# A change to a kernel

A Trainium2 kernel in raw Bass. Each change is traced through the code before it is run; then its result is given, and at the end why.

## The inputs

From the reference program:

~~~python
kernel_name = 'mk_dlrm_tower_d1_rec_r8_f79c23'
~~~

The reference program's inputs, by name, type and shape:

~~~text
r_dense_features: float32 [2048, 128]
ids: int32 [2048, 26]
tbl_0: float32 [1000, 128]
tbl_1: float32 [12500, 128]
tbl_2: float32 [1000, 128]
tbl_3: float32 [125000, 128]
tbl_4: float32 [1250, 128]
tbl_5: float32 [1000, 128]
tbl_6: float32 [12500, 128]
tbl_7: float32 [12500, 128]
tbl_8: float32 [1000, 128]
tbl_9: float32 [1250, 128]
tbl_10: float32 [1250, 128]
tbl_11: float32 [1000, 128]
tbl_12: float32 [1000, 128]
tbl_13: float32 [1250, 128]
tbl_14: float32 [12500, 128]
tbl_15: float32 [1000, 128]
tbl_16: float32 [12500, 128]
tbl_17: float32 [1000, 128]
tbl_18: float32 [12500, 128]
tbl_19: float32 [12500, 128]
tbl_20: float32 [1000, 128]
tbl_21: float32 [1000, 128]
tbl_22: float32 [1250, 128]
tbl_23: float32 [1000, 128]
tbl_24: float32 [1250, 128]
tbl_25: float32 [1000, 128]
W_top1: float32 [607, 512]
b_top1: float32 [512]
W_top2: float32 [512, 256]
b_top2: float32 [256]
W_top3: float32 [256, 1]
~~~

## The kernel

This version passes the check below. Lines that stand in the diff are not repeated here, as marked.

~~~python
import numpy as np
import concourse.bass as bass
from concourse import mybir
from contextlib import ExitStack
BATCH, DIM, TABLES = 2048, 128, 26
VOCAB = [1000, 12500, 1000, 125000, 1250, 1000, 12500, 12500, 1000, 1250, 1250, 1000, 1000, 1250,
         12500, 1000, 12500, 1000, 12500, 12500, 1000, 1000, 1250, 1000, 1250, 1000]
FEATURES = TABLES + 1
PAIRS = FEATURES * (FEATURES - 1) // 2
HIDDEN1, HIDDEN2 = 512, 256
BLOCK_LOOKUPS = [11] * 4
LOOKUPS, FEWEST = max(BLOCK_LOOKUPS), min(BLOCK_LOOKUPS)
LOOKED_UP = [t for t in range(TABLES) if VOCAB[t] == 1000][:LOOKUPS]
ORDER = [t + 1 for t in LOOKED_UP] + [t + 1 for t in range(TABLES) if t not in LOOKED_UP] + [0]
GATHERED = [f - 1 for f in ORDER[FEWEST:-1]]
SIDE = FEATURES - 1
BAND = 5
BLOCK = 512
def pair_list():
    pairs = []
    for r0 in range(0, SIDE - 1, BAND):
        pairs += [(r, s) for r in range(r0, r0 + BAND) for s in range(r0 + BAND - 1, SIDE)]
    pairs.append((SIDE - 1, SIDE - 1))
    for i in range(BAND - 1):
        pairs += [(r0 + i, s) for r0 in range(0, SIDE - 1, BAND) for s in range(r0 + i, r0 + BAND - 1)]
    return pairs
def pair_rows():
    rows = []
    for r, s in pair_list():
        a, b = sorted((ORDER[r], ORDER[s + 1]))
        rows.append(DIM + a * FEATURES - a * (a + 1) // 2 + (b - a - 1))
    assert len(set(rows)) == PAIRS
    return rows
def dlrm_tower(nc, dense, ids_gathered, ids_looked_up, tables, w1_dense, w1_pairs, b1, w2, b2, w3, out):
    fp32, fp32r = mybir.dt.float32, mybir.dt.float32r
    i32, i16, u32 = mybir.dt.int32, mybir.dt.int16, mybir.dt.uint32
    ALU, ACT = mybir.AluOpType, mybir.ActivationFunctionType
    TILE = 128
    TILES = BATCH // TILE
    BLOCKS = BATCH // BLOCK
    IN_BLOCK = BLOCK // TILE
    def grouped(features):
        n = -(-len(features) // 4)
        return [features[len(features) * e // n:len(features) * (e + 1) // n] for e in range(n)]
# ... lines 45 to 62 stand in the diff
        timed.append((time, len(timed), step))
    FIRST, LENGTH, GROUP_TIME = 98.0, 94.0, 5.0
    def begins(b):
        return 3.0 if b == 0 else 3.0 + FIRST + LENGTH * (b - 1)
    def ends(b):
        return begins(b) + (FIRST if b == 0 else LENGTH)
    def look_time(k, h):
# ... lines 70 to 76 stand in the diff
    for i in range(LOOKUPS):
        at(-20 + i, "load", i)
        at(-8 + 0.1 * i if i < 2 else look_time(i - 2, 1) - 0.1, "high", i)
        at(-7 + 0.1 * i if i < 2 else look_time(i - 2, 1) + 0.1, "low", i)
# ... lines 81 to 90 stand in the diff
        at(look_time(k, 1) + 0.01, "look_out", k)
    for t in range(TILES):
        for e in range(len(GROUP[t])):
            at(embed_time(t, e), "embed", t, e)
        before = GROUP_NO[t, len(GROUP[t]) - 1] - ROW_SLOTS
        at(embed_time(*GROUP_USES[before]) + 0.1 if before >= 0 else -3, "drow", t)
    for b in range(BLOCKS):
        first = b * IN_BLOCK
        last_rows = embed_time(first + IN_BLOCK - 1, len(GROUP[first]) - 1)
        at(last_rows - 3.0, "gram", first)
        at(last_rows + 0.4, "turn", first)
        at(last_rows + 0.5, "gram", first + 1)
        at(last_rows + 4.4, "gram", first + 2)
        at(last_rows + 4.5, "turn", first + 1)
        at(last_rows + 4.6, "pairs", first)
        at(last_rows + 8.5, "gram", first + 3)
        at(last_rows + 8.6, "turn", first + 2)
        at(last_rows + 8.7, "pairs", first + 1)
        at(last_rows + 12.7, "turn", first + 3)
        at(last_rows + 12.8, "pairs", first + 2)
        at(last_rows + 16.9, "pairs", first + 3)
# ... lines 112 to 126 stand in the diff
    last_step, through = [None] * EMB_BANKS, list(range(-EMB_BANKS, 0))
    for now, s in enumerate(STEPS):
        if s[0] in ("embed", "z") or (s[0] == "look" and s[2] == 0):
            i = through.index(min(through))
            emb_bank_of[s], emb_before[s] = i, last_step[i]
            last_step[i] = s
            through[i] = STEP_NO["look_out", s[1]] if s[0] == "look" else now
    placed = {s: i + 1 for i, s in enumerate(s for s in STEPS if s[0] in ("embed", "look_out"))}
    for b in range(1, BLOCKS):
        t = b * IN_BLOCK
        assert STEP_NO["l1", b - 1, 3] < STEP_NO["embed", t, len(GROUP[t]) - 1]
    ctx = ExitStack()
    with ctx:
        def sb(name, shape, dt=fp32):
            return ctx.enter_context(nc.sbuf_tensor(name, shape, dt))
        def sem(name):
            return ctx.enter_context(nc.semaphore(name))
        ident = sb("ident", [128, 128])
# ... lines 145 to 174 stand in the diff
        b2_sb = sb("b2_sb", [128, N2])
        row_number = sb("row_number", [128, CHUNKS])
        row_number_i = sb("row_number_i", [128, CHUNKS], i32)
        y_rows = sb("y_rows", [1, BLOCK])
        mix_ps, emb_ps = (ctx.enter_context(nc.psum_tensor(name, [128, 512 * GRAM_BANKS], fp32))
                          for name in ("mix_ps", "emb_ps"))
        gram_ps = [mix_ps, emb_ps]
        first_ids_in, ids_in = sem("first_ids_in"), sem("ids_in")
        rows_in = [sem(f"rows_in{s}") for s in range(ROW_SLOTS)]
        dense_in = [sem(f"dense_in{s}") for s in range(2)]
        raw_in = [sem(f"raw_in{i}") for i in range(LOOKUPS)]
        lids_in = [sem(f"lids_in{s}") for s in range(LIDS)]
        weights_in = sem("weights_in")
        y_out = sem("y_out")
        zeroed, const_ready = sem("zeroed"), sem("const_ready")
        hot_used = sem("hot_used")
# ... lines 191 to 216 stand in the diff
                engine.wait_ge(semaphore, count)
        def run(parts):
            for what, *n in STEPS:
                if what in parts:
                    parts[what](*n)
        def emb_bank(use):
            i = emb_bank_of[use]
            return emb_ps[:, 512 * i:512 * i + 512]
        def layer_bank(n):
            return mix_ps[:, 512 * n:512 * n + 512]
        def odd_before(step):
            return max([t + 1 for t in range(1, TILES, 2) if STEP_NO["gram", t] < STEP_NO[step]], default=0)
        def wait_emb_bank(engine, use):
            before = emb_before[use]
            if before is None or odd_before(before) < odd_before(use):
                wait(engine, turn_done, odd_before(use))
# ... lines 233 to 249 stand in the diff
                sp.dma_start(raw[:, i, 1, :], tables[LOOKED_UP[i]].rearrange("(p c) d -> p (c d)", c=CHUNKS)) \
                    .then_inc(raw_in[i], 16)
                if i == 2:
                    sp.dma_start(gather_ids[:, 1:TILES, :], ids_gathered[:, 1:TILES, :]).then_inc(ids_in, 16)
            def load_lids(k):
                wait(sp, hot_ready, CHUNKS * (k - LIDS + 1))
                b, i = LOOKS[k]
                sp.dma_start(lids[:, k % LIDS, :],
                             ids_looked_up[i:i + 1, b * BLOCK:(b + 1) * BLOCK].to_broadcast([128, BLOCK])) \
                    .then_inc(lids_in[k % LIDS], 16)
            def drow(t):
                use = GROUP_NO[t, len(GROUP[t]) - 1]
                wait(sp, embeds_done, use - ROW_SLOTS + 1)
# ... lines 263 to 275 stand in the diff
            sp.dma_start(gather_ids[:, 0, :], ids_gathered[:, 0, :]).then_inc(first_ids_in, 16)
            run({"load": load, "lids": load_lids, "drow": drow, "weights_load": weights_load})
        @block.gpsimd
        def _(pool):
            pool.memset(ident[:, :], 0.0).then_inc(zeroed, 1)
            pool.iota(row_number_i[:, :], pattern=[[1, CHUNKS]], base=0, channel_multiplier=CHUNKS) \
                .then_inc(zeroed, 1)
            pool.wait_ge(zeroed, 2)
            pool.affine_select(out=ident[:, :], in_=ident[:, :], compare_op=ALU.not_equal, fill=1.0,
                               base=0, pattern=[[-1, 128]], channel_multiplier=1).then_inc(const_ready, 1)
            pool.tensor_copy(row_number[:, :], row_number_i[:, :]).then_inc(const_ready, 1)
            pool.wait_ge(first_ids_in, 16)
            for t in range(TILES):
                if t == 1:
                    pool.wait_ge(ids_in, 16)
                if t % IN_BLOCK == 0:
                    wait(pool, grams_done, t)
                for e, group in enumerate(GROUP[t]):
                    use = GROUP_NO[t, e]
                    wait(pool, embeds_done, use - ROW_SLOTS + 1)
                    for q, f in enumerate(group):
                        if f < FEATURES - 1:
                            g = f - FEWEST
                            pool.indirect_dma_start(
                                out=rows[:, use % ROW_SLOTS, q, :], out_offset=None, in_=tables[GATHERED[g]],
                                in_offset=bass.IndirectOffsetOnAxis(ap=gather_ids[:, t, g:g + 1], axis=0),
                            ).then_inc(rows_in[use % ROW_SLOTS], 16)
        def rows_landed(use):
            return 16 * sum(len([f for f in GROUP[t][e] if f < FEATURES - 1])
                            for t, e in GROUP_USES[use % ROW_SLOTS:use + 1:ROW_SLOTS])
        @block.tensor
        def _(pe):
            def look(k, h):
                use, i = ("look", k, 0), LOOKS[k][1]
                bank = emb_bank(use)
                if h == 0:
                    wait_emb_bank(pe, use)
                    if k < LOOKUPS:
                        pe.wait_ge(table_low, k + 1)
                for c in range(h * CHUNKS // 2, (h + 1) * CHUNKS // 2):
                    n = k * CHUNKS + c
                    pe.wait_ge(hot_ready, n + 1)
                    cols = slice(DIM * c, DIM * c + DIM)
                    pe.matmul(bank[:, :], table_hl[:, i, 0, cols], hot[:, n % HOTS, :], start=(c == 0), stop=False)
                    pe.matmul(bank[:, :], table_hl[:, i, 1, cols], hot[:, n % HOTS, :],
                              start=False, stop=(c == CHUNKS - 1)).then_inc(hot_used, 1)
            def embed(t, e):
                use, n = ("embed", t, e), GROUP_NO[t, e]
                pe.wait_ge(rows_in[n % ROW_SLOTS], rows_landed(n))
                if e == len(GROUP[t]) - 1:
                    pe.wait_ge(dense_in[t % 2], 16 * (t // 2 + 1))
                wait_emb_bank(pe, use)
                for q in range(len(GROUP[t][e])):
                    last = pe.transpose(emb_bank(use)[:, 128 * q:128 * q + 128], rows[:, n % ROW_SLOTS, q, :], ident[:, :])
                last.then_inc(embeds_done, 1)
            def gram(t):
                b = t // IN_BLOCK
                pe.wait_ge(emb_placed, max(
                    [placed["look_out", k] for k in range(len(LOOKS)) if LOOKS[k][0] == b] +
                    [placed["embed", t, e] for e in range(len(GROUP[t]))]))
                wait(pe, turn_done, t - 1)
                if t % IN_BLOCK == 0 and b > 0:
                    pe.wait_ge(y_ready, b)
# ... lines 339 to 345 stand in the diff
                        col = 512 * (q // IN_BANK) + 2 * SIDE * (q % IN_BANK)
                        last = pe.matmul(gram_ps[t % 2][64 * g:64 * g + 64, col:col + 2 * SIDE],
                                         emb[:, at_pair + 1:at_pair + 65],
                                         bass.AP(emb, at_pair, [[EMB_WIDE, 128], [SECOND, 2], [1, SIDE]]),
                                         start=True, stop=True)
                last.then_inc(grams_done, 1)
            def z(b, c):
                use = ("z", b, c)
                if c == 0:
                    pe.wait_ge(pairs_done, (b + 1) * IN_BLOCK)
                wait_emb_bank(pe, use)
                for t in range(IN_BLOCK):
                    last = pe.transpose(emb_bank(use)[0:KCH[c], TILE * t:TILE * t + TILE],
                                        pairs[:, t, 128 * c:128 * c + KCH[c]], ident[:, :])
# ... lines 360 to 396 stand in the diff
                    last = pe.matmul(layer_bank(2)[0:1, :], w3_sb[:, m:m + 1], h2[:, m, :], start=(m == 0), stop=(m == N2 - 1))
                last.then_inc(l3_full, 1)
            pe.wait_ge(const_ready, 2)
            pe.wait_ge(gaps_zeroed, 2)
            for _ in range(WARM_UP):
                pe.matmul(mix_ps[:, 0:128], ident[:, :], ident[:, :], start=True, stop=True)
            run({"look": look, "embed": embed, "gram": gram, "z": z, "l1": l1, "l2": l2, "l3": l3})
        @block.scalar
        def _(act):
            def high(i):
                act.wait_ge(raw_in[i], 16)
                act.activation(table_hl[:, i, 0, :], raw[:, i, 1, :], ACT.Copy).then_inc(table_high, 1)
            def look_out(k):
                b, i = LOOKS[k]
                act.wait_ge(hot_used, CHUNKS * (k + 1))
                bank = emb_bank(("look", k, 0))
                act.activation(bass.AP(emb, i, [[EMB_WIDE, 128], [PAIR_WIDE, BLOCK // 2], [SECOND, 2]]),
                               bank.rearrange("p (u e) -> p u e", e=2), ACT.Copy).then_inc(emb_placed, 1)
            def embed(t, e):
                use = ("embed", t, e)
# ... lines 417 to 466 stand in the diff
                wait(act, y_out, 16 * b)
                act.activation(y_rows[:, :].rearrange("p (g q e) -> p g q e", q=32, e=2),
                               layer_bank(2)[0:1, :].rearrange("p (g e q) -> p g q e", e=2, q=32),
# ... lines 470 to 486 stand in the diff
            def low(i):
                dve.wait_ge(table_high, i + 1)
                dve.tensor_tensor(table_hl[:, i, 1, :], raw[:, i, 1, :], table_hl[:, i, 0, :].bitcast(fp32),
                                  ALU.subtract).then_inc(table_low, 1)
# ... lines 491 to 552 stand in the diff
    ids = np.asarray(inputs["ids"])
    w1 = np.asarray(inputs["W_top1"])
    low_ids = np.ascontiguousarray(ids[:, LOOKED_UP].T).view(np.int16)[:, 0::2]
    arrays = {
        "dense": np.ascontiguousarray(inputs["r_dense_features"]),
        "ids_gathered": np.ascontiguousarray(ids[:, GATHERED].reshape(-1, 128, len(GATHERED)).transpose(1, 0, 2)),
        "ids_looked_up": np.ascontiguousarray(low_ids),
        "w1_dense": np.ascontiguousarray(np.concatenate([w1[:DIM], w1[DIM + PAIRS:]])),
        "w1_pairs": np.ascontiguousarray(w1[pair_rows()]),
        "b1": np.ascontiguousarray(np.asarray(inputs["b_top1"]).reshape(-1, 128).T),
        "w2": np.ascontiguousarray(inputs["W_top2"]),
        "b2": np.ascontiguousarray(np.asarray(inputs["b_top2"]).reshape(-1, 128).T),
        "w3": np.ascontiguousarray(np.asarray(inputs["W_top3"]).reshape(-1, 128).T),
    }
    for t in range(TABLES):
        table = np.asarray(inputs[f"tbl_{t}"])
        fill = 1024 - VOCAB[t] if t in LOOKED_UP else 0
        arrays[f"table{t}"] = np.ascontiguousarray(np.pad(table, ((0, fill), (0, 0))))
    nc = bacc.Bacc("TRN2", target_bir_lowering=False, num_devices=1, dynamic_dma_scratch_size=4096)
    ap = {name: nc.dram_tensor(name, a.shape, mybir.dt.from_np(a.dtype), kind="ExternalInput").ap()
          for name, a in arrays.items()}
    out = nc.dram_tensor("y", (BATCH, 1), mybir.dt.float32, kind="ExternalOutput").ap()
    dlrm_tower(nc, ap["dense"], ap["ids_gathered"], ap["ids_looked_up"],
               [ap[f"table{t}"] for t in range(TABLES)], ap["w1_dense"], ap["w1_pairs"],
               ap["b1"], ap["w2"], ap["b2"], ap["w3"], out)
    return run_bass_kernel_spmd(nc, [arrays], core_ids=[0]).results[0]["y"]
~~~

## The check

Each version is built for the chip and then run in the instruction-level simulator with its race detector on. The run must end, and the outputs must be finite and agree with the reference within bounds. A version can fail by a data race, a semaphore race, a deadlock, NaN or inf, wrong values, a read of memory that it has not written, or a refusal by the build. The simulator fills memory that was never written with NaN and refuses most reads of bytes that still belong to an earlier tile.

## Change 1, to the kernel above

~~~diff
--- before.py
+++ after.py
@@ -45,18 +45,16 @@
     GROUP = [grouped(list(range(BLOCK_LOOKUPS[t // IN_BLOCK], FEATURES))) for t in range(TILES)]
     GROUP_USES = [(t, e) for t in range(TILES) for e in range(len(GROUP[t]))]
     GROUP_NO = {use: n for n, use in enumerate(GROUP_USES)}
-    ROW_SLOTS = 5
+    ROW_SLOTS = 8
     WARM_UP = 22
     CHUNKS = 8
     GRAM_BANKS, IN_BANK = 4, 8
     SECOND, PAIR_WIDE = 32, 59
     KCH = [128, 128, PAIRS - 256, DIM]
     N1, N2 = HIDDEN1 // 128, HIDDEN2 // 128
-    HOTS = 6
-    LIDS = 2
+    HOTS = 10
+    LIDS = 3
     EMB_BANKS = 4
-    Z_SLOTS = H1_SLOTS = 2
-    PAIR_SLOTS = 4
     LOOKS = [(b, i) for b in range(BLOCKS) for i in range(BLOCK_LOOKUPS[b])]
     timed = []
     def at(time, *step):
@@ -70,7 +68,7 @@
         b, i = LOOKS[k]
         if b == 0:
             return 9.0 + 5.3 * (i + h / 2)
-        return begins(b) + 9.6 + 5.6 * (i + h / 2)
+        return begins(b) + 4.8 + 5.8 * (i + h / 2)
     def embed_time(t, e):
         g = GROUP_NO[t, e] - GROUP_NO[t // IN_BLOCK * IN_BLOCK, 0]
         return begins(t // IN_BLOCK) + GROUP_TIME * (g + 1) + 2.9
@@ -81,10 +79,7 @@
     at(-5, "weights_load")
     for k in range(len(LOOKS)):
         at(look_time(k - LIDS, 1) + 2.0 if k >= LIDS else -30 + k, "lids", k)
-        if k and LOOKS[k][1] == 0:
-            at(begins(LOOKS[k][0]) + 7.0, "hots", k, 0)
-        else:
-            at(look_time(k - 1, 1) + 0.02 if k else -6.5, "hots", k, 0)
+        at(max(look_time(k - 1, 1) + 0.02, begins(LOOKS[k][0]) + 4.0) if k else -6.5, "hots", k, 0)
         at(look_time(k, 0) + 0.02 if k else -6.4, "hots", k, 1)
         for h in range(2):
             at(look_time(k, h), "look", k, h)
@@ -112,15 +107,14 @@
         after = ends(b)
         at(after + 0.1, "l1", b, 3)
         for c in range(3):
-            at(after + 6.5 + 0.1 * c, "z", b, c)
-            at(after + 8.5 + 3.0 * c, "l1", b, c)
+            at(after + 5.0 + 0.1 * c, "z", b, c)
+            at(after + 6.5 + 4.0 * c, "l1", b, c)
         for n in range(N1):
-            at(after + (15.0 + 0.7 * n if n < H1_SLOTS else 19.6 + 2.2 * (n - H1_SLOTS)), "h1", b, n)
-            at(after + 19.5 + 2.2 * n, "l2", b, n)
-        at(after + 27.5, "h2", b)
-        at(after + 28.5, "l3", b)
-    for j in range(6):
-        at(58 + 2 * j, "weights", j)
+            at(after + 16.0 + 1.0 * n, "h1", b, n)
+            at(after + 18.6 + 1.8 * n, "l2", b, n)
+        at(after + 25.5, "h2", b)
+        at(after + 27.0, "l3", b)
+    at(58, "weights")
     STEPS = [step for _, _, step in sorted(timed)]
     STEP_NO = {step: i for i, step in enumerate(STEPS)}
     emb_bank_of, emb_before = {}, {}
@@ -145,30 +139,22 @@
         EMB_WIDE = BLOCK // 2 * PAIR_WIDE + 8
         emb = sb("emb", [128, EMB_WIDE])
         room_at = nc.sbuf_base
-        room = sb("room", [128, 2 * (H1_SLOTS + Z_SLOTS) * BLOCK])
-        h1h = nc.alloc_sbuf_tensor_at("h1h", [128, H1_SLOTS, BLOCK], fp32r, offset=room_at)
-        h1l = nc.alloc_sbuf_tensor_at("h1l", [128, H1_SLOTS, BLOCK], fp32r, offset=room_at + H1_SLOTS * BLOCK * 4)
-        z_at = room_at + 2 * H1_SLOTS * BLOCK * 4
-        zh = nc.alloc_sbuf_tensor_at("zh", [128, Z_SLOTS, BLOCK], fp32r, offset=z_at)
-        zl = nc.alloc_sbuf_tensor_at("zl", [128, Z_SLOTS, BLOCK], fp32r, offset=z_at + Z_SLOTS * BLOCK * 4)
-        h2 = nc.alloc_sbuf_tensor_at("h2", [128, N2, BLOCK], fp32, offset=z_at)
-        w1_stage = nc.alloc_sbuf_tensor_at("w1_stage", [128, 5, HIDDEN1], fp32, offset=room_at)
-        w2_stage = nc.alloc_sbuf_tensor_at("w2_stage", [128, N1, HIDDEN2], fp32, offset=room_at + 5 * HIDDEN1 * 4)
+        room = sb("room", [128, 2 * SIDE * 32 + N1 * BLOCK])
+        turned = nc.alloc_sbuf_tensor_at("turned", [128, 2, SIDE, 32], fp32, offset=room_at)
+        z_x = nc.alloc_sbuf_tensor_at("z_x", [128, 3, BLOCK], fp32, offset=room_at)
+        h2 = nc.alloc_sbuf_tensor_at("h2", [128, N2, BLOCK], fp32, offset=room_at)
+        h1_at = room_at + 2 * SIDE * 32 * 4
+        pairs = nc.alloc_sbuf_tensor_at("pairs", [128, IN_BLOCK, PAIRS], fp32, offset=h1_at)
+        h1_x = nc.alloc_sbuf_tensor_at("h1_x", [128, N1, BLOCK], fp32, offset=h1_at)
+        w1_stage = nc.alloc_sbuf_tensor_at("w1_stage", [128, HIDDEN1], fp32, offset=h1_at)
         table_at = nc.sbuf_base
         table_hl = sb("table_hl", [128, LOOKUPS, 2, CHUNKS * DIM], fp32r)
         raw = nc.alloc_sbuf_tensor_at("raw", [128, LOOKUPS, 2, CHUNKS * DIM], fp32, offset=table_at)
         rows = sb("rows", [128, ROW_SLOTS, 4, DIM])
-        hot_at = nc.sbuf_base
         hot = sb("hot", [128, HOTS, BLOCK], fp32r)
-        turned = nc.alloc_sbuf_tensor_at("turned", [128, 2, SIDE, 32], fp32, offset=hot_at)
-        pairs = nc.alloc_sbuf_tensor_at("pairs", [128, PAIR_SLOTS, PAIRS], fp32, offset=hot_at + 2 * SIDE * 32 * 4)
         lids = sb("lids", [128, LIDS, BLOCK], i16)
-        dense_h = sb("dense_h", [128, BLOCK], fp32r)
-        dense_l = sb("dense_l", [128, BLOCK], fp32r)
-        w1h = sb("w1h", [128, 4, HIDDEN1], fp32r)
-        w1l = sb("w1l", [128, 4, HIDDEN1], fp32r)
-        w2h = sb("w2h", [128, N1, HIDDEN2], fp32r)
-        w2l = sb("w2l", [128, N1, HIDDEN2], fp32r)
+        w1_sb = sb("w1_sb", [128, 4, HIDDEN1])
+        w2_sb = sb("w2_sb", [128, N1, HIDDEN2])
         gather_ids = sb("gather_ids", [128, TILES, len(GATHERED)], i32)
         w3_sb = sb("w3_sb", [128, N2])
         b1_sb = sb("b1_sb", [128, N1])
@@ -191,26 +177,21 @@
         embeds_done = sem("embeds_done")
         grams_done = sem("grams_done")
         z_full = sem("z_full")
-        l1_done, h1_full = sem("l1_done"), sem("h1_full")
+        dense_used, h1_full = sem("dense_used"), sem("h1_full")
         l2_done = sem("l2_done")
         l3_full = sem("l3_full")
         table_high = sem("table_high")
         emb_placed = sem("emb_placed")
         pairs_done = sem("pairs_done")
-        z_high = sem("z_high")
-        h1_high = sem("h1_high")
+        z_ready = sem("z_ready")
+        h1_ready = sem("h1_ready")
         h2_ready = sem("h2_ready")
         y_ready = sem("y_ready")
-        w_high = sem("w_high")
-        stage_zeroed, w1_sum = sem("stage_zeroed"), sem("w1_sum")
+        w1_sum = sem("w1_sum")
         gaps_zeroed = sem("gaps_zeroed")
         table_low = sem("table_low")
         hot_ready = sem("hot_ready")
         turn_done = sem("turn_done")
-        dense_low = sem("dense_low")
-        z_low = sem("z_low")
-        h1_low = sem("h1_low")
-        w_low = sem("w_low")
         block = ctx.enter_context(nc.Block())
         def wait(engine, semaphore, count):
             if count > 0:
@@ -233,17 +214,10 @@
             elif before[0] == "look":
                 engine.wait_ge(emb_placed, placed["look_out", before[1]])
             elif before[0] == "z":
-                engine.wait_ge(z_low, 3 * before[1] + before[2] + 1)
-            elif before[2] == len(GROUP[before[1]]) - 1:
-                engine.wait_ge(dense_low, before[1] + 1)
+                engine.wait_ge(z_ready, 3 * before[1] + before[2] + 1)
             else:
                 engine.wait_ge(emb_placed, placed[before])
-        def dense_part(dense_x, t):
-            return dense_x[:, t % IN_BLOCK * TILE:t % IN_BLOCK * TILE + TILE]
-        def by_turn(x):
-            return x.rearrange("p (g e q) -> p g q e", g=2, e=2)
-        def by_number(x):
-            return x.rearrange("p (g q e) -> p g q e", g=2, e=2)
+        dense_part = bass.AP(emb, FEATURES - 1, [[EMB_WIDE, 128], [32 * PAIR_WIDE, BLOCK // 64], [SECOND, 2], [PAIR_WIDE, 32]])
         @block.sync
         def _(sp):
             def load(i):
@@ -263,13 +237,12 @@
                 sp.dma_start(rows[:, use % ROW_SLOTS, len(GROUP[t][-1]) - 1, :], dense[t * TILE:(t + 1) * TILE, :]) \
                     .then_inc(dense_in[t % 2], 16)
             def weights_load():
-                sp.dma_start(w1_stage[:, 0, :], w1_pairs[0:128, :]).then_inc(weights_in, 16)
-                sp.dma_start(w1_stage[:, 1, :], w1_pairs[128:256, :]).then_inc(weights_in, 16)
-                sp.wait_ge(stage_zeroed, 1)
-                sp.dma_start(w1_stage[0:KCH[2], 2, :], w1_pairs[256:PAIRS, :]).then_inc(weights_in, 16)
-                sp.dma_start(w1_stage[:, 3, :], w1_dense[0:DIM, :]).then_inc(weights_in, 16)
-                sp.dma_start(w1_stage[:, 4, :], w1_dense[DIM:2 * DIM, :]).then_inc(weights_in, 16)
-                sp.dma_start(w2_stage[:, :, :], w2.rearrange("(c p) n -> p c n", p=128)).then_inc(weights_in, 16)
+                sp.dma_start(w1_sb[:, 0, :], w1_pairs[0:128, :]).then_inc(weights_in, 16)
+                sp.dma_start(w1_sb[:, 1, :], w1_pairs[128:256, :]).then_inc(weights_in, 16)
+                sp.dma_start(w1_sb[0:KCH[2], 2, :], w1_pairs[256:PAIRS, :]).then_inc(weights_in, 16)
+                sp.dma_start(w1_sb[:, 3, :], w1_dense[0:DIM, :]).then_inc(weights_in, 16)
+                sp.dma_start(w1_stage[:, :], w1_dense[DIM:2 * DIM, :]).then_inc(weights_in, 16)
+                sp.dma_start(w2_sb[:, :, :], w2.rearrange("(c p) n -> p c n", p=128)).then_inc(weights_in, 16)
                 sp.dma_start(w3_sb[:, :], w3).then_inc(weights_in, 16)
                 sp.dma_start(b1_sb[:, :], b1).then_inc(weights_in, 16)
                 sp.dma_start(b2_sb[:, :], b2).then_inc(weights_in, 16)
@@ -339,7 +312,6 @@
                 if t % IN_BLOCK == 1:
                     pe.wait_ge(emb_placed, max(placed["embed", u, e] for u in range(t - 1, t + 3)
                                                for e in range(len(GROUP[u]))))
-                    pe.wait_ge(dense_low, (b + 1) * IN_BLOCK)
                 for q in range(32):
                     for g in range(2):
                         at_pair = (t % IN_BLOCK * 64 + 32 * g + q) * PAIR_WIDE
@@ -360,37 +332,28 @@
                 last.then_inc(z_full, 1)
             def l1(b, c):
                 if c == 3:
-                    high, low = dense_h[:, :], dense_l[:, :]
+                    x = dense_part
                     if b == 0:
-                        pe.wait_ge(w_low, 6)
+                        pe.wait_ge(weights_in, 16 * 9)
+                        pe.wait_ge(w1_sum, 1)
                     pe.wait_ge(turn_done, b * IN_BLOCK + 3)
-                    pe.wait_ge(dense_low, (b + 1) * IN_BLOCK)
                 else:
-                    slot = (3 * b + c) % Z_SLOTS
-                    high, low = zh[0:KCH[c], slot, :], zl[0:KCH[c], slot, :]
-                    pe.wait_ge(z_low, 3 * b + c + 1)
-                k = KCH[c]
+                    x = z_x[0:KCH[c], c, :]
+                    pe.wait_ge(z_ready, 3 * b + c + 1)
                 for n in range(N1):
-                    cols = slice(128 * n, 128 * n + 128)
-                    pe.matmul(layer_bank(n), w1h[0:k, c, cols], high, start=(c == 3), stop=False)
-                    pe.matmul(layer_bank(n), w1l[0:k, c, cols], high, start=False, stop=False)
-                    last = pe.matmul(layer_bank(n), w1h[0:k, c, cols], low, start=False, stop=(c == 2))
+                    last = pe.matmul(layer_bank(n), w1_sb[0:KCH[c], c, 128 * n:128 * n + 128], x,
+                                     start=(c == 3), stop=(c == 2))
                     if c == 2:
                         last.then_inc(h1_full, 1)
-                if c < 2:
-                    last.then_inc(l1_done, 1)
+                if c == 3:
+                    last.then_inc(dense_used, 1)
             def l2(b, n):
-                slot = n % H1_SLOTS
-                if n == 0:
-                    pe.wait_ge(h1_low, N1 * b + N2)
-                else:
-                    pe.wait_ge(h1_low, N1 * b + n + 1)
+                pe.wait_ge(h1_ready, N1 * b + max(n + 1, N2))
                 for m in range(N2):
-                    cols = slice(128 * m, 128 * m + 128)
-                    pe.matmul(layer_bank(m), w2h[:, n, cols], h1h[:, slot, :], start=(n == 0), stop=False)
-                    pe.matmul(layer_bank(m), w2l[:, n, cols], h1h[:, slot, :], start=False, stop=False)
-                    last = pe.matmul(layer_bank(m), w2h[:, n, cols], h1l[:, slot, :], start=False, stop=(n == N1 - 1))
-                last.then_inc(l2_done, 1)
+                    last = pe.matmul(layer_bank(m), w2_sb[:, n, 128 * m:128 * m + 128], h1_x[:, n, :],
+                                     start=(n == 0), stop=(n == N1 - 1))
+                    if n == N1 - 1:
+                        last.then_inc(l2_done, 1)
             def l3(b):
                 pe.wait_ge(h2_ready, N2 * (b + 1))
                 for m in range(N2):
@@ -417,50 +380,43 @@
                 bank, n, first = emb_bank(use), len(GROUP[t][e]), GROUP[t][e][0]
                 act.wait_ge(embeds_done, GROUP_NO[t, e] + 1)
                 if e == len(GROUP[t]) - 1:
-                    act.activation(by_turn(dense_part(dense_h, t)), by_number(bank[:, 128 * n - 128:128 * n]), ACT.Copy)
+                    wait(act, dense_used, t // IN_BLOCK)
                 at_pair = t % IN_BLOCK * 64 * PAIR_WIDE
                 act.activation(bass.AP(emb, at_pair + first, [[EMB_WIDE, 128], [PAIR_WIDE, 64], [SECOND, 2], [1, n]]),
                                bank[:, 0:128 * n].rearrange("p (k u e) -> p u e k", k=n, e=2), ACT.Copy) \
                     .then_inc(emb_placed, 1)
             def pair_copies(t):
                 act.wait_ge(turn_done, t + 1)
-                slot, pair_slot, col = t % 2, t % PAIR_SLOTS, 0
+                if t == 0:
+                    act.wait_ge(w1_sum, 1)
+                slot, col = t % 2, 0
                 for r0 in range(0, SIDE - 1, BAND):
                     wide = SIDE - (r0 + BAND - 1)
-                    act.activation(pairs[:, pair_slot, col:col + BAND * wide].rearrange("p (r s) -> p r s", r=BAND),
+                    act.activation(pairs[:, t % IN_BLOCK, col:col + BAND * wide].rearrange("p (r s) -> p r s", r=BAND),
                                    turned[:, slot, r0:r0 + BAND, r0 + BAND - 1:SIDE], ACT.Copy)
                     col += BAND * wide
-                act.activation(pairs[:, pair_slot, col:col + 1], turned[:, slot, SIDE - 1, SIDE - 1:SIDE], ACT.Copy)
+                act.activation(pairs[:, t % IN_BLOCK, col:col + 1], turned[:, slot, SIDE - 1, SIDE - 1:SIDE], ACT.Copy)
                 col += 1
                 for i in range(BAND - 1):
                     wide = BAND - 1 - i
                     last = act.activation(
-                        pairs[:, pair_slot, col:col + BAND * wide].rearrange("p (k s) -> p k s", k=BAND),
+                        pairs[:, t % IN_BLOCK, col:col + BAND * wide].rearrange("p (k s) -> p k s", k=BAND),
                         bass.AP(turned, slot * SIDE * 32 + 33 * i, [[2 * SIDE * 32, 128], [33 * BAND, BAND], [1, wide]]),
                         ACT.Copy)
                     col += BAND * wide
                 assert col == PAIRS
                 last.then_inc(pairs_done, 1)
             def z(b, c):
-                use, i = ("z", b, c), 3 * b + c
-                act.wait_ge(z_full, i + 1)
-                if i == 0:
-                    act.wait_ge(w_low, 6)
-                if c == 0:
-                    wait(act, l3_full, b)
-                if c == 2:
-                    act.wait_ge(l1_done, 2 * b + 1)
-                act.activation(zh[0:KCH[c], i % Z_SLOTS, :], emb_bank(use)[0:KCH[c], :], ACT.Copy).then_inc(z_high, 1)
+                act.wait_ge(z_full, 3 * b + c + 1)
+                act.activation(z_x[0:KCH[c], c, :], emb_bank(("z", b, c))[0:KCH[c], :], ACT.Copy).then_inc(z_ready, 1)
             def h1(b, n):
                 act.wait_ge(h1_full, N1 * b + n + 1)
-                if n >= H1_SLOTS:
-                    act.wait_ge(l2_done, N1 * b + n - H1_SLOTS + 1)
-                bank = layer_bank(n)
-                act.activation(h1h[:, n % H1_SLOTS, :], bank, ACT.Relu, bias=b1_sb[:, n:n + 1])
-                act.activation(bank, bank, ACT.Relu, bias=b1_sb[:, n:n + 1]).then_inc(h1_high, 1)
+                if b == 0 and n == 0:
+                    act.wait_ge(weights_in, 16 * 9)
+                act.activation(h1_x[:, n, :], layer_bank(n), ACT.Relu, bias=b1_sb[:, n:n + 1]).then_inc(h1_ready, 1)
             def h2_out(b):
-                act.wait_ge(l2_done, N1 * (b + 1))
                 for m in range(N2):
+                    act.wait_ge(l2_done, N2 * b + m + 1)
                     act.activation(h2[:, m, :], layer_bank(m), ACT.Relu, bias=b2_sb[:, m:m + 1]).then_inc(h2_ready, 1)
             def l3(b):
                 act.wait_ge(l3_full, b + 1)
@@ -470,17 +426,8 @@
                                ACT.Copy).then_inc(y_ready, 1)
                 act.wait_ge(y_ready, b + 1)
                 act.dma_start(out[b * BLOCK:(b + 1) * BLOCK, :].rearrange("s o -> o s"), y_rows[:, :]).then_inc(y_out, 16)
-            def weights(j):
-                act.wait_ge(weights_in, 16 * 9)
-                if j == 3:
-                    act.wait_ge(w1_sum, 1)
-                if j < 4:
-                    act.activation(w1h[:, j, :], w1_stage[:, j, :], ACT.Copy).then_inc(w_high, 1)
-                else:
-                    half = slice(2 * (j - 4), 2 * (j - 4) + 2)
-                    act.activation(w2h[:, half, :], w2_stage[:, half, :], ACT.Copy).then_inc(w_high, 1)
             run({"high": high, "look_out": look_out, "embed": embed, "pairs": pair_copies, "z": z,
-                 "h1": h1, "h2": h2_out, "l3": l3, "weights": weights})
+                 "h1": h1, "h2": h2_out, "l3": l3})
             act.wait_ge(y_out, 16 * BLOCKS)
         @block.vector
         def _(dve):
@@ -491,62 +438,29 @@
             def hots(k, h):
                 if h == 0:
                     dve.wait_ge(lids_in[k % LIDS], 16 * (k // LIDS + 1))
-                    b, i = LOOKS[k]
-                    if i == 0:
-                        wait(dve, z_full, 3 * b)
                 for c in range(h * CHUNKS // 2, (h + 1) * CHUNKS // 2):
                     n = k * CHUNKS + c
                     wait(dve, hot_used, n - HOTS + 1)
                     dve.tensor_scalar(hot[:, n % HOTS, :], lids[:, k % LIDS, :],
                                       row_number[:, c:c + 1], None, ALU.is_equal).then_inc(hot_ready, 1)
-            def embed(t, e):
-                if e < len(GROUP[t]) - 1:
-                    return
-                use, n = ("embed", t, e), len(GROUP[t][e])
-                dve.wait_ge(emb_placed, placed[use])
-                dve.tensor_tensor(by_turn(dense_part(dense_l, t)), by_number(emb_bank(use)[:, 128 * n - 128:128 * n]),
-                                  by_turn(dense_part(dense_h, t)).bitcast(fp32), ALU.subtract).then_inc(dense_low, 1)
             def turn(t):
                 dve.wait_ge(grams_done, t + 1)
                 wait(dve, pairs_done, t - 1)
-                for j in range(4):
-                    part = slice(32 * j, 32 * j + 32)
+                for part, right in ((slice(0, 128), 0), (slice(32, 64), 1), (slice(96, 128), 1)):
                     banks = gram_ps[t % 2][part, :].rearrange("p (h x) -> p h x", h=GRAM_BANKS)
                     grams = banks[:, :, 0:2 * SIDE * IN_BANK].rearrange("p h (q r) -> p r h q", r=2 * SIDE)
                     last = dve.transpose(
                         turned[part, t % 2, :, :].rearrange("p r (h q) -> p r h q", h=GRAM_BANKS).bitcast(u32),
-                        grams[:, SIDE * (j % 2):SIDE * (j % 2) + SIDE].bitcast(u32))
+                        grams[:, SIDE * right:SIDE * right + SIDE].bitcast(u32))
                 last.then_inc(turn_done, 1)
-            def z(b, c):
-                use, i = ("z", b, c), 3 * b + c
-                dve.wait_ge(z_high, i + 1)
-                part, slot = slice(0, KCH[c]), i % Z_SLOTS
-                dve.tensor_tensor(zl[part, slot, :], emb_bank(use)[part, :], zh[part, slot, :].bitcast(fp32),
-                                  ALU.subtract).then_inc(z_low, 1)
-            def h1(b, n):
-                dve.wait_ge(h1_high, N1 * b + n + 1)
-                slot = n % H1_SLOTS
-                dve.tensor_tensor(h1l[:, slot, :], layer_bank(n), h1h[:, slot, :].bitcast(fp32),
-                                  ALU.subtract).then_inc(h1_low, 1)
-            def weights(j):
-                if j == 0:
-                    dve.wait_ge(weights_in, 16 * 9)
-                    dve.tensor_tensor(w1_stage[:, 3, :], w1_stage[:, 3, :], w1_stage[:, 4, :], ALU.add) \
-                        .then_inc(w1_sum, 1)
-                dve.wait_ge(w_high, j + 1)
-                if j < 4:
-                    dve.tensor_tensor(w1l[:, j, :], w1_stage[:, j, :], w1h[:, j, :].bitcast(fp32), ALU.subtract) \
-                        .then_inc(w_low, 1)
-                else:
-                    half = slice(2 * (j - 4), 2 * (j - 4) + 2)
-                    dve.tensor_tensor(w2l[:, half, :], w2_stage[:, half, :], w2h[:, half, :].bitcast(fp32),
-                                      ALU.subtract).then_inc(w_low, 1)
-            dve.memset(w1_stage[:, 2, :], 0.0).then_inc(stage_zeroed, 1)
+            def weights():
+                dve.wait_ge(weights_in, 16 * 9)
+                dve.tensor_tensor(w1_sb[:, 3, :], w1_sb[:, 3, :], w1_stage[:, :], ALU.add).then_inc(w1_sum, 1)
             dve.memset(bass.AP(emb, FEATURES, [[EMB_WIDE, 128], [PAIR_WIDE, BLOCK // 2], [1, SECOND - FEATURES]]),
                        0.0).then_inc(gaps_zeroed, 1)
             dve.memset(emb[:, BLOCK // 2 * PAIR_WIDE:EMB_WIDE], 0.0).then_inc(gaps_zeroed, 1)
             dve.wait_ge(const_ready, 2)
-            run({"low": low, "hots": hots, "embed": embed, "turn": turn, "z": z, "h1": h1, "weights": weights})
+            run({"low": low, "hots": hots, "turn": turn, "weights": weights})
 def kernel(**inputs):
     import concourse.bacc as bacc
     from concourse.bass_utils import run_bass_kernel_spmd
~~~

### Trace

1. The diff, hunk by hunk.
 - Constants: `ROW_SLOTS` 5→8, `HOTS` 6→10, `LIDS` 2→3. `Z_SLOTS`, `H1_SLOTS` and `PAIR_SLOTS` go.
 - Times: later-block `look_time` becomes +4.8 with 5.8 spacing. `hots` first halves, `z`, `l1`, `h1`, `l2`, `h2` and `l3` move. There is one `weights` step at 58.
 - SBUF: `room` holds `turned`/`z_x`/`h2` at its start and `pairs`/`h1_x`/`w1_stage` behind. `hot` no longer overlays anything. `w1_sb` and `w2_sb` (fp32) replace the high/low pairs.
 - Semaphores: `dense_used`, `z_ready`, `h1_ready` are new. `l1_done`, `z_high`, `h1_high`, `w_high`, `dense_low`, `z_low`, `h1_low`, `w_low`, `stage_zeroed` go.
 - `wait_emb_bank`: `z` users wait on `z_ready`, last embeds on `emb_placed`. `dense_part` is an access pattern over `emb`.
 - DMAs: weights land in `w1_sb`, `w1_stage`, `w2_sb`.
 - PE: `gram` drops `dense_low`; `l1` and `l2` use one fp32 matmul; `l2_done` is counted per `m`.
 - ACT: `embed`, `pair_copies`, `z`, `h1`, `h2_out` change; `weights` goes.
 - DVE: `hots` loses its `z_full` wait, `turn` uses three transposes, the subtractions of `embed`, `z`, `h1` and `weights` go.

2. Space, bytes per partition: ident 512, emb 15112·4 = 60448, room 3712·4 = 14848, table_hl 90112, rows 16384, hot 20480, lids 3072, w1_sb 8192, w2_sb 4096, gather_ids 16·15·4 = 960, small tiles 96, y_rows 2048. The total is 221248. The Trainium skill's SBUF page gives 224 KiB active; less the 4096-byte scratch requested here, 225280 remain. The old total by the same sum is 223808, so the new one is smaller and fits.

3. Overlays inside `room`. `turned` is 1664 floats, `z_x` 1536, `h2` 1024. Behind them lie 2048 floats: `pairs` uses 1404, `h1_x` 2048, `w1_stage` 512. All fit.
 Does the first `pair_copies` overwrite `w1_stage` before DVE reads it? `if t == 0: act.wait_ge(w1_sum, 1)` orders it.
 Does `turn(4)` overwrite `h2` before `l3(0)` reads it? `gram(4)` has `pe.wait_ge(y_ready, b)`, which follows `l3_full`, and `turn` waits on `grams_done`. Closed.
 Does `h2_out` overwrite `z_x` too soon? It waits `l2_done`, which follows `h1_ready`, `h1_full` and the `l1` matmuls. Closed.
 Does `h1` overwrite `pairs` too soon? `h1_full` comes from `l1(b, 2)`, issued after the `z` transposes, and MATMULs complete in program order. Closed.

4. Weights. There are nine DMAs: three for pairs, two dense halves, w2, w3, b1, b2. `16 * 9` matches. Rows 95..127 of `w1_sb[:, 2]` are unwritten, but `l1` reads `0:KCH[2]` = 0:95. `l1(0,3)` waits both `weights_in` and `w1_sum`.

5. Dense operand. Offset 26, groups of 32 pairs (8), e (2), q (32) give 512 columns in (g, e, q) order, the order that the `y_rows` rearrange undoes. The embed writes column 26 because `first` = 23 and n = 4. The next block's overwrite waits `dense_used` ≥ b, incremented once per `l1(b, 3)`. The `gram` with `t % IN_BLOCK == 1` waits for all the block's embeds. Closed.

6. `turn`. The first transpose writes all 128 partitions with the left half; the next two overwrite 32..63 and 96..127 with the right half. Is the rewrite ordered without a semaphore? The skill's Vector page says that an instruction whose output starts in another quadrant than the last is held until earlier ones finish: quadrants 0, 1, 3 satisfy that. The source columns were written, since each gram writes 64 rows by 52 columns. The final bytes equal the old four transposes. How the race detector sees this is not shown.

7. Layer banks. `l2(b, 0)` waits `h1_ready` ≥ 4b+2, so banks 0 and 1 have been read by `h1` before they are overwritten. `h2_out` m = 0 waits 2b+1 and m = 1 waits 2b+2, matching one increment per `m` at n = 3. Closed.

8. The moved `z` steps. PE and ACT each take their own subset of `STEPS`, sorted by time, so one timed `z` entry fixes both PE's and ACT's place for it. Is `z(b, 0)` still behind everything it needs on ACT?
 PE `z` has `pe.wait_ge(pairs_done, (b + 1) * IN_BLOCK)`. ACT `z` has `act.wait_ge(z_full, 3 * b + c + 1)`. ACT itself gives `pairs_done`, in `pair_copies`, one per tile. Hence on ACT `pairs(4b+3)` must stand before `z(b, 0)`.

9. Numbers. Features 11..26 are 16, so `grouped` makes 4 groups per tile and 16 per block. For the last tile's last group, g = 15, so `last_rows` = begins + 5·16 + 2.9 = begins + 82.9. `at(last_rows + 16.9, "pairs", first + 3)` gives begins + 99.8.
 Block 0: `ends` = begins + 98, `z` at +5.0 gives begins + 103.0, after 99.8. Good.
 Block 1: `ends` = begins + 94, `z(1, 0)` at begins + 99.0, `z(1, 1)` at 99.1, `z(1, 2)` at 99.2. All three precede 99.8.
 Blocks 2 and 3 repeat block 1. In absolute time, begins(1) = 101: `z(1, 0)` at 200.0 and `pairs(7)` at 200.8.
 The old offset 6.5 gave begins + 100.5, behind 99.8, so the passing code had the right order.

10. Following block 1. ACT finishes `pairs(6)` (82.9 + 12.8 = 95.7), so `pairs_done` is 7. Its next relevant step is `z(1, 0)`, waiting `z_full` ≥ 4. After block 0, `z_full` is 3. PE reaches `z(1, 0)` and waits `pairs_done` ≥ 8. The eighth increment is in `pair_copies(7)`, behind ACT's blocked wait. Does any other instruction increment either semaphore? `pairs_done` comes only from `pair_copies`, and `z_full` from PE `z`'s `last.then_inc(z_full, 1)`. ACT's queue is strict FIFO and its waits sit in its own stream, so neither can proceed.
 The omitted lines do not reorder this: `run` iterates `STEPS` as sorted, and the `pairs` time, both waits and the constants are printed.

11. Other moved times. `hots` of a new block start at begins + 4.0, before the look at +4.8. `weights` at 58 precedes `turn(0)` at 86.3. `l1(b, 3)` at after + 0.1 needs `turn(4b+2)` at begins + 91.5. These close.

12. Weighing. Space, overlays, weight counts and dense order hold. The three-transpose rewrite is only a small possible race. The certain fault is the order on ACT in block 1: `z(1, 0)` stands ahead of `pairs(7)`, while PE's `z(1, 0)` needs `pairs(7)`. Block 0 should complete, then PE and ACT should wait on each other for ever. The forecast is a deadlock.

Verdict before the run: it deadlocks (chance of passing: 3 in 100).

### Result

The version failed with a data race.

~~~text
RaceCondition: Single-core race (core 0)
WRITE(turned_49) without proper synchronization with prior op WRITE(turned_49) which is DVE instruction #103, but this WRITE is only synchronized with DVE instructions through #102.
Prior Instruction I-4515 : DVE StreamTranspose wait:S[grams_done]>=1 out=[dt.uint32@turned_49_set:[[1664, 128], [1, 832]]] in=[dt.uint32@mix_ps_set:[[2048, 128], [1, 26], [512, 4], [52, 8]]] 
Current Instruction I-4516 : DVE StreamTranspose out=[dt.uint32@turned_49_set+53248:[[1664, 32], [1, 832]]] in=[dt.uint32@mix_ps_set+65562:[[2048, 32], [1, 26], [512, 4], [52, 8]]] 
~~~

## Why change 1 failed

Another version passed the same check. Against the failing version:

~~~diff
--- before.py
+++ after.py
@@ -95,15 +95,15 @@
         at(last_rows - 3.0, "gram", first)
         at(last_rows + 0.4, "turn", first)
         at(last_rows + 0.5, "gram", first + 1)
-        at(last_rows + 4.4, "gram", first + 2)
-        at(last_rows + 4.5, "turn", first + 1)
-        at(last_rows + 4.6, "pairs", first)
-        at(last_rows + 8.5, "gram", first + 3)
-        at(last_rows + 8.6, "turn", first + 2)
-        at(last_rows + 8.7, "pairs", first + 1)
-        at(last_rows + 12.7, "turn", first + 3)
-        at(last_rows + 12.8, "pairs", first + 2)
-        at(last_rows + 16.9, "pairs", first + 3)
+        at(last_rows + 4.1, "gram", first + 2)
+        at(last_rows + 4.2, "turn", first + 1)
+        at(last_rows + 4.3, "pairs", first)
+        at(last_rows + 7.7, "gram", first + 3)
+        at(last_rows + 7.8, "turn", first + 2)
+        at(last_rows + 7.9, "pairs", first + 1)
+        at(last_rows + 11.3, "turn", first + 3)
+        at(last_rows + 11.4, "pairs", first + 2)
+        at(last_rows + 14.6, "pairs", first + 3)
         after = ends(b)
         at(after + 0.1, "l1", b, 3)
         for c in range(3):
@@ -191,7 +191,7 @@
         gaps_zeroed = sem("gaps_zeroed")
         table_low = sem("table_low")
         hot_ready = sem("hot_ready")
-        turn_done = sem("turn_done")
+        all_turned, turn_done = sem("all_turned"), sem("turn_done")
         block = ctx.enter_context(nc.Block())
         def wait(engine, semaphore, count):
             if count > 0:
@@ -452,6 +452,9 @@
                     last = dve.transpose(
                         turned[part, t % 2, :, :].rearrange("p r (h q) -> p r h q", h=GRAM_BANKS).bitcast(u32),
                         grams[:, SIDE * right:SIDE * right + SIDE].bitcast(u32))
+                    if not right:
+                        last.then_inc(all_turned, 1)
+                        dve.wait_ge(all_turned, t + 1)
                 last.then_inc(turn_done, 1)
             def weights():
                 dve.wait_ge(weights_in, 16 * 9)
~~~

The new `turn` loop issues three transposes. The first has `part` = `slice(0, 128)` and writes `turned` in every partition. The second, `slice(32, 64)`, rewrites 32 partitions of it, with no wait between them. The message names this pair in `turned_49`: I-4515 writes 128 partitions from offset 0. I-4516 writes 32 from 53248 = 32 · 1664, which is partition 32. The later write is synchronized only through DVE #102, and the first transpose is #103. The deciding rule comes from the message: the detector takes no order from two DVE instructions following each other. The third transpose overlaps the first in the same way (not run).

Hunk 2 creates `all_turned`. Hunk 3 increments it on the first transpose and waits for `t + 1`, so both overwrites are ordered; that is a real cure for the detector.

On a chip, the Trainium skill's Vector page says that an instruction whose output starts in another quadrant than the last is held until every earlier Vector instruction has finished. The outputs start in quadrants 0, 1 and 3, so by that model only the checker objects. The page and the message disagree here; the page calls its rule a model without a vendor source, and no chip run shows it.

The trace in hindsight. Step 6 reached the overlap and closed it on the skill's held rule, then noted "How the race detector sees this is not shown" and left it there. What step 6 says of the chip agrees with the skill's page, but it did not settle the check, whose detector wanted a wait between the two writes. Step 12 reduced it to "a small possible race". The printed code showed the habit: `pool.wait_ge(zeroed, 2)` stands between two Pool instructions, and the passing kernel's four transposes wrote disjoint parts, `slice(32 * j, 32 * j + 32)`, so none needed a wait.

The deadlock of steps 9 and 10 recounts correctly: `pairs(7)` at begins + 99.8, `z(1, 0)` at 99.0, on ACT in FIFO order. It follows from the code but was not run, since `turn(0)` comes in block 0, earlier. The passing version lacks it: hunk 1 puts the last `pairs` at 82.9 + 14.6 = 97.5. So the ranking in step 12 was wrong, as the race is certain on every schedule and met first.

To carry over. When a change lets one DVE instruction write a whole tile and later DVE ones overwrite part of it, look for a wait or an explicit drain between them; the chip's held rule, which orders them where the later output starts in another quadrant than the last, does not satisfy this race detector.
